# A change to a kernel

A Trainium2 kernel in raw Bass. Each change is traced through the code before it is run; then its result is given, and at the end why.

## The inputs

From the reference program:

~~~python
kernel_name = 'mk_seq_preln_d1_jaxref_r8_daf3a8'
~~~

The reference program's inputs, by name, type and shape:

~~~text
L0_attn_x: float32 [1, 2048, 256]
L0_attn_global_tokens: float32 [1, 16, 256]
L0_attn_ln_scale: float32 [256]
L0_attn_ln_bias: float32 [256]
L0_attn_Wq: float32 [256, 256]
L0_attn_Wk: float32 [256, 256]
L0_attn_Wv: float32 [256, 256]
L0_attn_Wo: float32 [256, 256]
L0_ffn_gate_w: float32 [64, 256]
L0_ffn_w_gate: float32 [64, 176, 256]
L0_ffn_w_up: float32 [64, 176, 256]
L0_ffn_w_down: float32 [64, 256, 176]
L0_ffn_sh_gate: float32 [352, 256]
L0_ffn_sh_up: float32 [352, 256]
L0_ffn_sh_down: float32 [256, 352]
~~~

## The kernel

This version passes the check below. Parts that the changes do not touch are left out, as marked.

~~~python
from contextlib import ExitStack
import concourse.bass as bass
from concourse import mybir
F32 = mybir.dt.float32
BF16 = mybir.dt.bfloat16
I32 = mybir.dt.int32
U32 = mybir.dt.uint32
ALU = mybir.AluOpType
ACT = mybir.ActivationFunctionType
AX = mybir.AxisListType
P = 128
T, D = 2048, 256
NT = T // P
DC = D // P
H, HD, G, WIN = 16, 16, 16, 32
BLK = 64
NB = P // BLK
WK = WIN + BLK
NK = WK + G
RG = 4
NJ = H // RG
HV = HD + 1
EX, TOPK, F, FS = 64, 6, 176, 352
CAP = 2 * ((T * TOPK + EX - 1) // EX)
MAIN = 256
TPE = CAP // P
FT = F - P
W1C = 2 * P + 64 + FT
META = D
ROW = 272
ZW = 2176
LN_EPS = 1e-5
SM_SCALE = float(HD) ** -0.5
NEG = -1e30
BIG = 1 << 15
UN = 4
SG = 512
class Step:
    def __init__(self, off, i=None, coef=0):
        self.off, self.i, self.coef = off, i, coef
    def __add__(self, n):
        return Step(self.off + n, self.i, self.coef)
    def __sub__(self, n):
        return self + -n
    def times(self, per, n=0):
        const = per * self.off + n
        return const if self.i is None else self.i * (per * self.coef) + const
    def turn(self, per, n=0, ring=UN):
        const = per * (self.off // ring) + n
        return const if self.i is None else self.i * (per * self.coef // ring) + const
    @property
    def slot(self):
        return self.off % UN
    @property
    def odd(self):
        return self.off % 2
    def first(self, n=1):
        return self.i is None and self.off < n
def build(nc, x, glob, ln_s, ln_b, wq, wk, wv, wo, gate, w1, w2, shg, shu, shd, out):
    rows = nc.dram_tensor("expert_rows", (EX * CAP, ROW), F32, kind="Internal").ap()
    acc_a = nc.dram_tensor("acc_a", (T + CAP, D), F32, kind="Internal").ap()
    acc_b = nc.dram_tensor("acc_b", (T + CAP, D), F32, kind="Internal").ap()
    with ExitStack() as ctx:
        def sb(name, shape, dt=F32):
            return ctx.enter_context(nc.sbuf_tensor(name, shape, dt))
        def sem(name):
            return ctx.enter_context(nc.semaphore(name))
        def sem2(name, n=2):
            return [sem(f"{name}{j}") for j in range(n)]
        PS = ctx.enter_context(nc.psum_tensor("PS", [P, 8, 512], F32))
        passed = sem("passed")
        def hold(e, sm, value):
            e.wait_ge(sm, value)
            if not isinstance(value, int):
                e.sem_inc(passed, 1)
        ident = sb("ident", [P, P])
        tri = sb("tri", [P, P], BF16)
        ones = sb("ones", [P, P], BF16)
        mask = sb("mask", [P, 2, NB, NK])
        parity = sb("parity", [P, 2])
        iota_e = sb("iota_e", [P, EX])
        token1 = sb("token1", [P, NT])
        spare1 = sb("spare1", [P, TPE])
        lns = sb("lns", [P, 2, DC])
        gT = sb("gT", [P, DC, G])
        wq_s, wk_s, wv_s, wo_s = (sb(n, [P, DC, D]) for n in ("wq_s", "wk_s", "wv_s", "wo_s"))
        gate_s = sb("gate_s", [P, DC, EX])
        shg_s = sb("shg_s", [P, DC, FS])
        shu_s = sb("shu_s", [P, DC, FS])
        shd_s = sb("shd_s", [P, 3, D])
        XA = sb("XA", [P, NT, D])
        XN = sb("XN", [P, 2, D])
# ... lines 93 to 106 left out
        QT = sb("QT", [P, 2, DC, NB, 2, BLK])
        KW = sb("KW", [P, 2, DC, NB, NK])
        VS = sb("VS", [P, 2, H, HV])
        VW = sb("VW", [P, 2, NB, H, HV])
        SM = sb("SM", [P, 2, H, NK])
        smax = sb("smax", [P, H])
        PT = sb("PT", [P, 2, NJ, P])
        rden = sb("rden", [P, H])
        AO = sb("AO", [P, 2, D])
        AOT = sb("AOT", [P, 2, DC, P])
        X1 = sb("X1", [P, NT, D])
        XR = sb("XR", [P, 2, ROW])
        X2T = sb("X2T", [P, 2, DC, P])
        X2all = sb("X2all", [P, DC, T])
        gmax = sb("gmax", [P, 1])
        gexp = sb("gexp", [P, EX])
        gsum = sb("gsum", [P, 1])
        ginv = sb("ginv", [P, 1])
# ... lines 125 to 129 left out
        hotp = sb("hotp", [P, TOPK, EX])
        M = sb("M", [P, EX], BF16)
        Macc = sb("Macc", [P, EX], BF16)
        place = sb("place", [P, EX])
        over = sb("over", [P, TOPK])
        slotf = sb("slotf", [P, 2, TOPK])
        slot = sb("slot", [P, 2, TOPK], I32)
        cmaxf = sb("cmaxf", [P, 1])
        cmax = sb("cmax", [P, 1], I32)
        SS = sb("SS", [P, 2, SG])
        SH = sb("SH", [P, 3, SG])
        W1 = sb("W1", [P, UN, DC, W1C])
        W2 = sb("W2", [P, UN, 2, D])
        XG = sb("XG", [P, UN, 2, ROW])
        XET = sb("XET", [P, 2, DC, MAIN])
        hit = sb("hit", [P, 2, TOPK])
        wsel = sb("wsel", [P, UN, 2])
        lost = sb("lost", [P, 2])
        dest = sb("dest", [P, UN, 2], I32)
        SL = sb("SL", [P, 2, 2, MAIN])
        HE = sb("HE", [P, 2, 2, MAIN])
        YE = sb("YE", [P, UN, 2, D])
        zero = sb("zero", [P, ZW])
        w_loaded = sem("w_loaded")
        sh_loaded = sem("sh_loaded")
        init_done = sem("init_done")
        dconst = sem("dconst")
        zero_ready, rows_zeroed = sem("zero_ready"), sem2("rows_zeroed", TPE)
        glob_done, glob_evac = sem("glob_done"), sem("glob_evac")
        x_loaded = sem2("x_loaded", 4)
        dve_0 = sem("dve_0")
        dve_b, dve_c, dve_d = sem("dve_b"), sem("dve_c"), sem("dve_d")
        pool_d = sem("pool_d")
        norm_ready = sem("norm_ready")
# ... lines 164 to 173 left out
        aot_done, aot_evac = sem("aot_done"), sem("aot_evac")
        wo_done, x1_ready, x2_ready = sem("wo_done"), sem("x1_ready"), sem("x2_ready")
        x2t_evac = sem("x2t_evac")
        gate_done, gmax_ready, gexp_ready = sem("gate_done"), sem("gmax_ready"), sem("gexp_ready")
        row_ready = sem("row_ready")
        m_ready, pos_done, pos_evac = sem("m_ready"), sem("pos_done"), sem("pos_evac")
        slot_ready, slot_stored = sem("slot_ready"), sem2("slot_stored")
        cnt_done, cmax_ready = sem("cnt_done"), sem("cmax_ready")
        routed = sem("routed")
        sh_done, sh_silu, sh_mul = sem("sh_done"), sem("sh_silu"), sem("sh_mul")
        shd_done, sh_add = sem("shd_done"), sem("sh_add")
        a_ready, b_ready = sem("a_ready"), sem("b_ready")
        ew_loaded = sem2("ew_loaded", UN)
        idx_ready = sem("idx_ready")
# ... lines 188 to 199 left out
        AOT_ps = PS[:, 4, 0:D].rearrange("p (c q) -> p c q", c=DC)
        X2T_ps = PS[:, 4, D:2 * D].rearrange("p (c q) -> p c q", c=DC)
        XT_ps = PS[:, 5, 0:D].rearrange("p (c q) -> p c q", c=DC)
        V_ps = PS[:, 5, D:2 * D]
        O_ps = PS[:, 5, 0:H * HV].rearrange("p (h v) -> p h v", h=H)
        WO_ps = PS[:, 6, 0:D]
        gate_ps = PS[:, 6, D:D + EX]
        pos_ps = PS[:, 6, D + EX:D + 2 * EX]
        cnt_ps = PS[:, 6, D + 2 * EX:D + 3 * EX]
        Q_ps = PS[:, 7, 0:D].rearrange("p (c q) -> p c q", c=DC)
        K_ps = PS[:, 7, D:2 * D].rearrange("p (c q) -> p c q", c=DC)
        def steps(engine, step):
            for j in range(PEEL):
                step(Step(j))
            with engine.Fori(0, (NT - PEEL) // 2) as i:
                step(Step(PEEL, i, 2))
                step(Step(PEEL + 1, i, 2))
            for j in range(3):
                step(Step(NT + j))
        def in_flight(engine, step):
            for j in range(UN):
                step(Step(j))
            with engine.Fori(0, EX // UN - 2) as i:
                for j in range(UN):
                    step(Step(UN + j, i, UN))
            for j in range(UN):
                step(Step(EX - UN + j))
        def has(e):
            return e.i is not None or 0 <= e.off < EX
        def has_a(s):
            return s.i is not None or s.off < NT
        def has_b(s):
            return s.i is not None or 1 <= s.off <= NT
        def has_c(s):
            return s.i is not None or 2 <= s.off <= NT + 1
        def has_d(s):
            return s.i is not None or s.off >= 3
        TAIL = (4, 7)
        NP = 11
        NW = 8
        PEEL = 6
        NBS, NC, ND, NE = 3, 12, 11, 3
        ctx.enter_context(nc.allow_low_precision(reason="whole numbers up to 16"))
        block = ctx.enter_context(nc.Block())
        @block.sync
        def _(sp):
            for q in range(4):
                n = NT // 4
                sp.dma_start(X1[:, q * n:(q + 1) * n, :], x[q * n * P:(q + 1) * n * P, :].rearrange("(t p) d -> p t d", p=P))\
                  .then_inc(x_loaded[q], 16)
            chunk = "(c p) n -> p c n"
            sp.dma_start(lns[:, 0, :], ln_s).then_inc(w_loaded, 16)
# ... lines 252 to 254 left out
            sp.dma_start(shg_s[:, :, :], shg.rearrange(chunk, p=P)).then_inc(sh_loaded, 16)
            def weights(e, j):
                sp.dma_start(W1[:, j], w1[bass.ds(e, 1)].rearrange("e p c n -> p (e c) n")).then_inc(ew_loaded[j], 16)
                sp.dma_start(W2[:, j, 0, :], w2[bass.ds(e, 1), 0:P].rearrange("e p n -> p (e n)")).then_inc(ew_loaded[j], 16)
                sp.dma_start(W2[0:FT, j, 1, :], w2[bass.ds(e, 1), P:F].rearrange("e p n -> p (e n)")).then_inc(ew_loaded[j], 16)
            slots = rows.rearrange("(e t p) r -> e p t r", t=TPE, p=P)
            def expert_rows(e, j, first, nt):
                sp.dma_start(XG[:, j, 0:nt, :], slots[bass.ds(e, 1), :, first:first + nt, :].rearrange("e p t r -> p (e t) r"))\
                  .then_inc(xg_loaded[j], 16)
            sp.wait_ge(dconst, 1)
            for j in range(UN):
                weights(j, j)
            def step(s):
                if has_a(s):
                    hold(sp, v_evac, s.times(1, 1))
                    if not s.first(2):
                        hold(sp, pv_done, s.times(RG, -RG))
                    sp.dma_start(VW[WIN:WK, s.odd, 0], VS[0:BLK, s.odd]).then_inc(vw_loaded[s.odd], 16)
                    sp.dma_start(VW[0:WK, s.odd, 1], VS[BLK - WIN:P, s.odd]).then_inc(vw_loaded[s.odd], 16)
                    if not s.first():
                        sp.dma_start(VW[0:WIN, s.odd, 0], VS[P - WIN:P, 1 - s.odd]).then_inc(vw_loaded[s.odd], 16)
            steps(sp, step)
            n0 = MAIN // P
            sp.wait_ge(routed, 1)
            for j in range(UN):
                expert_rows(j, j, 0, n0)
            for g in range(T // SG):
                n = SG // P
# ... lines 283 to 310 left out
        def _(pe):
            pe.wait_ge(w_loaded, 16 * NW)
            pe.wait_ge(init_done, 1)
            for c in range(DC):
                for d in range(DC):
# ... lines 316 to 321 left out
            def scores(b):
                pe.wait_ge(qk_evac, b.times(1, 1))
                if not b.first():
                    pe.wait_ge(pt_evac, b.times(RG))
                for half in range(2):
                    for c in range(DC):
                        for k in range(NB):
                            for g in (2 * half, 2 * half + 1):
                                r = slice(32 * g, 32 * g + 32)
                                mm = pe.matmul(S_ps[:, g, NB * c + k, :],
                                               QT[r, b.odd, c, k].rearrange("p e q -> p (e q)"),
                                               KW[r, b.odd, c, k, :], start=True, stop=True)
                    mm.then_inc(s_done, 1)
            def step(s):
                a, b, c, d = s, s - 1, s - 2, s - 3
                if has_b(s):
                    scores(b)
                if has_c(s):
                    pe.wait_ge(ao_ready, c.times(1, 1))
                    for k in range(DC):
                        mm = pe.transpose(AOT_ps[:, k, :], AO[:, c.odd, k * P:(k + 1) * P], ident[:, :])
                if has_d(s):
                    pe.wait_ge(x2_ready, d.times(1, 1))
                    for k in range(DC):
                        mm = pe.transpose(X2T_ps[:, k, :], XR[:, d.odd, k * P:(k + 1) * P], ident[:, :])
                if has_c(s) or has_d(s):
                    mm.then_inc(aot_done, 1)
                if has_a(s):
                    pe.wait_ge(xn_ready, a.times(1, 1))
                    if s.first():
                        pe.wait_ge(glob_evac, 1)
                    if not s.first():
                        pe.wait_ge(v_evac, a.times(1))
                    for k in range(DC):
                        mm = pe.transpose(XT_ps[:, k, :], XN[:, a.odd, k * P:(k + 1) * P], ident[:, :])
                    mm.then_inc(xt_done, 1)
                if has_c(s):
                    pe.wait_ge(aot_evac, c.times(1, 1))
                    if not c.first(2):
                        pe.wait_ge(slot_ready, c.times(1, -1))
                    for k in range(DC):
                        mm = pe.matmul(WO_ps, AOT[:, c.odd, k, :], wo_s[:, k, :], start=(k == 0), stop=(k == DC - 1))
                    mm.then_inc(wo_done, 1)
                if has_a(s):
                    pe.wait_ge(xt_evac, a.times(1, 1))
                    if not s.first():
# ... lines 368 to 373 left out
                    mm.then_inc(qk_done, 1)
                    for m in range(DC):
                        mm = pe.matmul(V_ps, xnT[:, a.odd, m, :], wv_s[:, m, :], start=(m == 0), stop=(m == DC - 1))
                    mm.then_inc(v_done, 1)
                if has_d(s):
                    pe.wait_ge(x2t_evac, d.times(1, 1))
                    if has_c(s):
                        pe.wait_ge(x1_ready, c.times(1, 1))
                    else:
                        pe.wait_ge(slot_ready, d.times(1))
                    for k in range(DC):
                        mm = pe.matmul(gate_ps, X2T[:, d.odd, k, :], gate_s[:, k, :], start=(k == 0), stop=(k == DC - 1))
                    mm.then_inc(gate_done, 1)
                if has_b(s):
                    def transposes(n):
                        pe.wait_ge(exp_ready, b.times(RG, 1 + n))
                        for k in range(NJ):
                            mm = pe.transpose(PT_ps[:, n, k, :], SM[:, b.odd, NJ * n + k, :], ident[:, :])
                        mm.then_inc(pt_done, 1)
                    def values(n):
                        pe.wait_ge(pt_evac, b.times(RG, n + 1))
                        if n == 0:
                            lo = 48 * (b.off // 2) + 48 - (0 if b.odd else 16)
                            pe.wait_ge(vw_loaded[b.odd], lo if b.i is None else b.i * 48 + lo)
                            pe.wait_ge(v_evac, min(b.off + 2, NT) if b.i is None else b.times(1, 2))
                        for k in range(DC):
                            for e in range(2):
# ... lines 401 to 410 left out
                if has_d(s):
                    pe.wait_ge(m_ready, d.times(1, 1))
                    pe.wait_ge(gexp_ready, d.times(1, 1))
                    pe.matmul(pos_ps, tri[:, :], M[:, :], start=True, stop=False)
                    pe.matmul(pos_ps, ones[:, :], Macc[:, :], start=False, stop=True).then_inc(pos_done, 1)
            steps(pe, step)
            pe.wait_ge(slot_ready, NT)
            pe.matmul(cnt_ps, ones[:, :], Macc[:, :], start=True, stop=True).then_inc(cnt_done, 1)
            pe.wait_ge(sh_loaded, 16 * 4)
            def shared(g):
                for f in range(3):
                    fw = min(P, FS - f * P)
                    n = 3 * 1
                    if g.first() and f < 2:
                        pass
                    else:
                        pe.wait_ge(sh_mul, g.times(3, f - 1))
                    par = f % 2
                    for u, w in enumerate((shg_s, shu_s)):
                        for d in range(DC):
                            mm = pe.matmul(PS[0:fw, 2 * par + u, :], w[:, d, f * P:f * P + fw],
                                           X2all[:, d, bass.ds(g.times(SG), SG)], start=(d == 0), stop=(d == DC - 1))
                    mm.then_inc(sh_done, 1)
                pe.wait_ge(sh_mul, g.times(3, 3))
                for t in range(SG // P):
                    if not (g.first() and t < 2):
                        pe.wait_ge(sh_add, g.times(SG // P, t - 1))
                    for f in range(3):
                        fw = min(P, FS - f * P)
                        mm = pe.matmul(PS[:, 4 + t % 2, 0:D], SH[0:fw, f, t * P:(t + 1) * P], shd_s[0:fw, f, :],
                                       start=(f == 0), stop=(f == 2))
                    mm.then_inc(shd_done, 1)
# ... lines 443 to 447 left out
            most = pe.value_load(cmax[0:1, 0:1], min_val=0, max_val=T)
            def experts(base, nt):
                n = nt * P
                def rows_t(e):
                    pe.wait_ge(xg_loaded[e.slot], e.turn(16, 16 + base * 16 // UN))
                    if base or not e.first(2):
                        pe.wait_ge(et_evac, e.times(1, base - 1))
                    for t in range(nt):
                        for d in range(DC):
                            mm = pe.transpose(PS[:, e.odd, d * MAIN + t * P:d * MAIN + (t + 1) * P],
                                              XG[:, e.slot, t, d * P:(d + 1) * P], ident[:, :])
                    mm.then_inc(et_done, 1)
                def hidden(e):
                    j, q = e.slot, e.odd
                    pe.wait_ge(ew_loaded[j], e.turn(48, 48 + base * 48 // UN))
                    pe.wait_ge(et_evac, e.times(1, base + 1))
                    if base or not e.first(2):
# ... lines 465 to 474 left out
                def down(e):
# ... lines 476 to 484 left out
                    mm.then_inc(dn_done, 1)
                def step(e):
                    if has(e + 1):
                        hidden(e + 1)
                    if has(e + 2):
                        rows_t(e + 2)
                    down(e)
# ... lines 492 to 501 left out
        @block.scalar
        def _(act):
            act.dma_start(shu_s[:, :, :], shu.rearrange("(c p) n -> p c n", p=P)).then_inc(sh_loaded, 16)
            act.dma_start(shd_s[:, 0:2, :], shd[0:2 * P, :].rearrange("(c p) n -> p c n", p=P)).then_inc(sh_loaded, 16)
            act.dma_start(shd_s[0:FS - 2 * P, 2, :], shd[2 * P:FS, :]).then_inc(sh_loaded, 16)
            act.wait_ge(zero_ready, 1)
            for q in range(4):
                act.wait_ge(x_loaded[q], 16)
            halves = rows.rearrange("(e t h r) w -> t h e (r w)", t=TPE, h=2, r=P // 2)
            for t in range(TPE):
                for h in range(2):
                    act.dma_start(halves[t, h].rearrange("e (n w) -> e n w", w=ZW),
                                  zero[h * EX:(h + 1) * EX, :].unsqueeze(1).broadcast_to([EX, P // 2 * ROW // ZW, ZW]))\
                       .then_inc(rows_zeroed[t], 16)
            na = (T + CAP) // P * D // 4
            act.dma_start(acc_a.rearrange("(p n) d -> p (n d)", p=P).rearrange("p (n w) -> p n w", w=na),
                          zero[:, 0:na].unsqueeze(1).broadcast_to([P, 4, na])).then_inc(a_ready, 16)
            act.dma_start(acc_b[T:T + CAP, :].rearrange("(p n) d -> p (n d)", p=P), zero[:, 0:CAP // P * D])\
               .then_inc(b_ready, 16)
            act.wait_ge(w_loaded, 16 * NW)
            act.wait_ge(dconst, 2)
            act.wait_ge(glob_done, 1)
            gk = PS[:, 6, 0:DC * G].rearrange("p (c g) -> p c g", c=DC)
# ... lines 525 to 529 left out
            def normalise(a):
                t = bass.ds(a.times(1), 1)
                if not a.first(2):
                    act.wait_ge(xt_done, a.times(1, -1))
                act.activation(XN[:, a.odd, :], XA[:, t, :].rearrange("p t d -> p (t d)"), ACT.Identity,
                               bias=nmean2[:, t], scale=rstd2[:, t]).then_inc(xn_ready, 1)
            def exps(b, g):
                act.wait_ge(max_ready, b.times(2, g // 2 + 1))
                for k in range(NJ):
                    h = NJ * g + k
                    i = act.activation(SM[:, b.odd, h], SM[:, b.odd, h], ACT.Exp, bias=smax[:, h:h + 1])
                i.then_inc(exp_ready, 1)
            def step(s):
                a, b, c, d = s, s - 1, s - 2, s - 3
                if has_a(s):
# ... lines 545 to 550 left out
                if has_d(s):
                    act.wait_ge(aot_done, d.times(1, 2))
                    act.copy(X2T[:, d.odd], X2T_ps)
                    act.copy(X2all[:, :, bass.ds(d.times(P), P)], X2T_ps).then_inc(x2t_evac, 1)
                if has_a(s):
                    act.wait_ge(xt_done, a.times(1, 1))
# ... lines 557 to 566 left out
                if has_a(s):
# ... lines 568 to 580 left out
                    if not s.first(2):
                        p = a - 1
                        lo = 48 * (p.off // 2) + 48 - (0 if p.odd else 16)
                        act.wait_ge(vw_loaded[p.odd], lo if p.i is None else p.i * 48 + lo)
                    act.copy(VS[:, a.odd, :, 0:HD], V_ps.rearrange("p (h v) -> p h v", h=H)).then_inc(v_evac, 1)
                def gate_exp():
                    act.wait_ge(gmax_ready, d.times(1, 1))
                    act.activation(gexp[:, :], gate_ps, ACT.Exp, bias=gmax[:, 0:1],
                                   accum_out=gsum[:, 0:1]).then_inc(gexp_ready, 1)
# ... lines 590 to 599 left out
                if has_d(s):
                    act.wait_ge(pos_done, d.times(1, 1))
                    if not d.first():
                        act.wait_ge(slot_ready, d.times(1))
                    act.copy(place[:, :], pos_ps).then_inc(pos_evac, 1)
            act.wait_ge(norm_ready, 1)
            steps(act, step)
            def shared(g):
                for f in range(3):
                    fw = min(P, FS - f * P)
                    act.wait_ge(sh_done, g.times(3, f + 1))
                    if not (g.first() and f < 2):
                        act.wait_ge(sh_mul, g.times(3, f - 1))
                    act.activation(SS[0:fw, f % 2, :], PS[0:fw, 2 * (f % 2), :], ACT.Silu).then_inc(sh_silu, 1)
# ... lines 614 to 636 left out
                def step(e):
                    if has(e + 1):
                        silus(e + 1)
                    weighted(e)
# ... lines 641 to 649 left out
        def _(dve):
# ... lines 651 to 664 left out
                def __init__(self, sem, s, per, base=0):
                    self.sem, self.s, self.per, self.n, self.base = sem, s, per, 0, base
# ... lines 667 to 674 left out
                def end(self):
                    assert self.n == self.per, (self.n, self.per)
# ... lines 677 to 688 left out
            for t in range(NT):
                if t % (NT // 4) == 0:
                    dve.wait_ge(x_loaded[t // (NT // 4)], 16)
                dve.bn_stats(stats[:, t, :], X1[:, t, :]).then_inc(stat1, 1)
            dve.wait_ge(stat1, NT)
# ... lines 694 to 708 left out
            dve.scalar_tensor_tensor(out=nmean2[:, :], in0=mv2[:, :, 0], scalar=-1.0, in1=rstd2[:, :],
                                     op0=ALU.mult, op1=ALU.mult).then_inc(norm_ready, 1)
            def layernorm(link, dst, src):
                link(dve.bn_stats(stats3[:, :], src), held=True)
                link(dve.bn_aggr(mv3[:, :], stats3[:, :]))
                v, y, t, b = nv[:, 0:1], ny[:, 0:1], nt_[:, 0:1], ni[:, 0:1]
                link(dve.tensor_scalar(v, mv3[:, 1:2], LN_EPS, None, ALU.add))
                link(dve.tensor_scalar(b, v.bitcast(I32), 1, None, ALU.logical_shift_right))
                link(dve.tensor_scalar(y.bitcast(I32), b, -1.0, float(0x5F3759DF), ALU.mult, ALU.add))
                link(dve.tensor_scalar(v, v, -0.5, None, ALU.mult))
                for k in range(3):
                    link(dve.scalar_tensor_tensor(out=t, in0=y, scalar=v, in1=y, op0=ALU.mult, op1=ALU.mult))
                    link(dve.scalar_tensor_tensor(out=rstd3[:, :] if k == 2 else y, in0=t, scalar=1.5, in1=y,
                                                  op0=ALU.add, op1=ALU.mult))
                return dve.tensor_scalar(dst, src, mv3[:, 0:1], rstd3[:, 0:1], ALU.subtract, ALU.mult)
            def split(v):
                return v.rearrange("p (c k) n -> p c k n", c=DC)
            def softmax_half(link, b, k):
                mk = mask[:, 0 if b.first() else 1]
                dve.wait_ge(s_done, b.times(2, k + 1))
                if k == 0 and not b.first(2):
                    dve.wait_ge(pt_done, b.times(RG, -RG))
                for gg in range(2):
                    i = dve.scalar_tensor_tensor(out=split(SM_v[:, b.odd, 2 * k + gg]), in0=split(S_ps[:, 2 * k + gg]),
                                                 scalar=SM_SCALE, in1=mk.unsqueeze(1).broadcast_to([P, DC, NB, NK]),
                                                 op0=ALU.mult, op1=ALU.add)
                    if gg:
                        i.then_inc(s_read, 1)
                    else:
                        link(i)
                dve.wait_ge(s_read, b.times(2, k + 1))
                if k == 0 and not b.first():
                    dve.wait_ge(exp_ready, b.times(RG))
                h = slice(8 * k, 8 * k + 8)
                dve.tensor_reduce(smax[:, h], SM[:, b.odd, h, :], AX.X, ALU.max, negate=True).then_inc(max_ready, 1)
            def signal(ins, sm, s):
                ins.then_inc(sm, 1)
                dve.wait_ge(sm, s.times(1, 1))
            def step(s):
                b, c, d = s - 1, s - 2, s - 3
                lb = Chain(dve_b, b, NBS)
                lc = Chain(dve_c, c, NC)
                ld = Chain(dve_d, d, ND)
                if has_b(s):
                    softmax_half(lb, b, 0)
                    softmax_half(lb, b, 1)
                if has_c(s):
                    xr = XR[:, c.odd, :]
                    dve.wait_ge(wo_done, c.times(1, 1))
                    dve.wait_ge(res_ready, 4)
                    x1 = X1[:, bass.ds(c.times(1), 1), :].rearrange("p t d -> p (t d)")
                    dve.tensor_tensor(x1, WO_ps, x1, ALU.add).then_inc(x1_ready, 1)
                    hold(dve, x1_ready, c.times(1, 1))
                    if not c.first(2):
                        hold(dve, slot_stored[c.odd], c.turn(96, ring=2))
                    signal(layernorm(lc, xr[:, 0:D], x1), x2_ready, c)
                    lc.end()
                if has_d(s):
                    xr = XR[:, d.odd, :]
                    dve.wait_ge(gate_done, d.times(1, 1))
                    signal(dve.tensor_reduce(gmax[:, :], gate_ps, AX.X, ALU.max, negate=True), gmax_ready, d)
                    dve.wait_ge(gexp_ready, d.times(1, 1))
                    ld(dve.reciprocal(ginv[:, :], gsum[:, :]))
                    ld(dve.tensor_scalar(gexp[:, :], gexp[:, :], ginv[:, 0:1], None, ALU.mult), held=True)
                    ld(dve.max(top[:, :], gexp[:, :]), held=True)
                    ld(dve.max_index(topi[:, :], top[:, :], gexp[:, :]))
                    idx, wts = (xr[:, META + k * TOPK:META + (k + 1) * TOPK] for k in range(2))
                    ld(dve.tensor_copy(idx, topi[:, 0:TOPK]))
                    if not d.first():
                        dve.wait_ge(slot_ready, d.times(1))
                    ld(dve.tensor_scalar(slotf[:, d.odd, :], idx, float(CAP), -float(BIG * (CAP - 1)), ALU.mult, ALU.add))
                    ld(dve.tensor_tensor(hot[:, :, :], iota_e[:, :].unsqueeze(1).broadcast_to([P, TOPK, EX]),
                                         idx.unsqueeze(2).broadcast_to([P, TOPK, EX]), ALU.is_equal))
                    signal(dve.tensor_reduce(M[:, :], hot[:, :, :].rearrange("p k e -> p e k"), AX.X, ALU.add),
                           m_ready, d)
                    ld(dve.tensor_reduce(wsum[:, :], top[:, 0:TOPK], AX.X, ALU.add))
                    ld(dve.tensor_scalar(wsum[:, :], wsum[:, :], 1e-20, None, ALU.add))
                    ld(dve.reciprocal(winv[:, :], wsum[:, :]))
                    ld(dve.tensor_scalar(wts, top[:, 0:TOPK], winv[:, 0:1], None, ALU.mult))
                    signal(dve.tensor_copy(xr[:, META + 2 * TOPK:META + 2 * TOPK + 1], token1[:, bass.ds(d.times(1), 1)]),
                           row_ready, d)
                if has_b(s):
                    dve.wait_ge(pv_done, b.times(RG, RG))
                    if not b.first(2):
                        dve.wait_ge(aot_done, b.times(1, -1))
                    lb(dve.reciprocal(rden[:, :], O_ps[:, :, HD]))
                    signal(dve.tensor_tensor(AO[:, b.odd, :].rearrange("p (h v) -> p h v", h=H), O_ps[:, :, 0:HD],
                                             rden[:, :].unsqueeze(2).broadcast_to([P, H, HD]), ALU.mult), ao_ready, b)
                    lb.end()
                if has_d(s):
                    ld.end()
            steps(dve, step)
            dve.wait_ge(cnt_done, 1)
            dve.tensor_reduce(cmaxf[:, :], cnt_ps, AX.X, ALU.max).then_inc(dconst, 1)
            dve.wait_ge(dconst, 3)
            dve.tensor_copy(cmax[:, :], cmaxf[:, :]).then_inc(cmax_ready, 1)
            def shared(g):
                for f in range(3):
                    fw = min(P, FS - f * P)
                    dve.wait_ge(sh_silu, g.times(3, f + 1))
                    if not g.first() and f == 0:
                        dve.wait_ge(shd_done, g.times(SG // P))
                    dve.tensor_tensor(SH[0:fw, f, :], SS[0:fw, f % 2, :], PS[0:fw, 2 * (f % 2) + 1, :],
                                      ALU.mult).then_inc(sh_mul, 1)
                for t in range(SG // P):
                    dve.wait_ge(shd_done, g.times(SG // P, t + 1))
                    x1 = X1[:, bass.ds(g.times(SG // P, t), 1), :].rearrange("p t d -> p (t d)")
                    dve.tensor_tensor(x1, PS[:, 4 + t % 2, 0:D], x1, ALU.add).then_inc(sh_add, 1)
            shared(Step(0))
            with dve.Fori(0, T // SG - 1) as i:
# ... lines 819 to 821 left out
            def experts(base, nt, first):
                n = nt * P
                def choices(e):
                    j = e.slot
                    link = Chain(dve_e, e, NE, base * NE)
                    dve.wait_ge(xg_loaded[j], e.turn(16, 16 + base // UN * 16))
                    if base or not e.first(UN):
                        dve.wait_ge(y_stored[j], e.turn(16 * nt, base // UN * 32))
                    idx, wts = (XG[:, j, 0:nt, META + k * TOPK:META + (k + 1) * TOPK] for k in range(2))
                    token = XG[:, j, 0:nt, META + 2 * TOPK]
                    hh = hit[:, 0:nt, :]
                    link(dve.scalar_tensor_tensor(out=hh, in0=idx, scalar=iota_e[:, bass.ds(e.times(1), 1)], in1=wts,
                                                  op0=ALU.is_equal, op1=ALU.mult))
                    link(dve.tensor_reduce(wsel[:, j, 0:nt], hh, AX.X, ALU.add))
                    link(dve.scalar_tensor_tensor(out=lost[:, 0:nt], in0=token, scalar=0.0, in1=spare1[:, first:first + nt],
                                                  op0=ALU.is_equal, op1=ALU.mult))
                    dve.scalar_tensor_tensor(out=dest[:, j, 0:nt], in0=lost[:, 0:nt], scalar=-1.0, in1=token,
                                             op0=ALU.add, op1=ALU.add).then_inc(idx_ready, 1)
                    link.end()
                def rows_t(e):
                    dve.wait_ge(et_done, e.times(1, base + 1))
                    if base or not e.first(2):
                        dve.wait_ge(gt_done, e.times(1, base - 1))
                    dve.tensor_copy(XET[:, e.odd, :, 0:n],
                                    PS[:, e.odd, :].rearrange("p (c n) -> p c n", c=DC)[:, :, 0:n]).then_inc(et_evac, 1)
                def products(e):
# ... lines 848 to 854 left out
                    dve.tensor_tensor(HE[0:FT, q, 1, 0:n], SL[0:FT, q, 1, 0:n], PS[64:64 + FT, TAIL[q], 0:n], ALU.mult)\
                       .then_inc(h_ready, 1)
                def step(e):
                    if has(e + 1):
                        products(e + 1)
                    if has(e + 2):
                        rows_t(e + 2)
                    if has(e + 1):
                        choices(e + 1)
# ... lines 864 to 875 left out
        def _(pool):
            count = [0]
            def link(ins):
                count[0] += 1
                ins.then_inc(cst, 1)
                pool.wait_ge(cst, count[0])
# ... lines 882 to 893 left out
                                                pattern=[[1, WK]], channel_multiplier=-1))
                        link(pool.affine_select(out=mk, in_=mk, compare_op=ALU.is_ge, fill=NEG, base=WIN,
                                                pattern=[[-1, WK]], channel_multiplier=1))
            link(pool.memset(mask[:, 0, 0, 0:WIN], NEG))
            link(pool.iota(iota_e[:, :], pattern=[[1, EX]], base=0, channel_multiplier=0,
                           allow_small_or_imprecise_dtypes=True))
            link(pool.iota(token1[:, :], pattern=[[P, NT]], base=1, channel_multiplier=1,
                           allow_small_or_imprecise_dtypes=True))
            pool.iota(spare1[:, :], pattern=[[P, TPE]], base=T + 1, channel_multiplier=1,
                      allow_small_or_imprecise_dtypes=True).then_inc(init_done, 1)
            for q in range(4):
                n = NT // 4
                pool.wait_ge(xa_ready, n * (q + 1))
                pool.tensor_tensor(X1[:, q * n:(q + 1) * n, :], X1[:, q * n:(q + 1) * n, :], XA[:, q * n:(q + 1) * n, :],
                                   ALU.add).then_inc(res_ready, 1)
            class PoolChain:
                def __init__(self, d):
                    self.d, self.n = d, 0
                def __call__(self, ins):
                    self.n += 1
                    ins.then_inc(pool_d, 1)
                    hold(pool, pool_d, self.d.times(NP, self.n))
            def step(s):
                if has_d(s):
                    d = s - 3
                    hold(pool, pos_evac, d.times(1, 1))
                    lp = PoolChain(d)
                    lp(pool.tensor_tensor(hotp[:, :, :], hot[:, :, :],
                                          place[:, :].unsqueeze(1).broadcast_to([P, TOPK, EX]), ALU.mult))
                    lp(pool.tensor_tensor(Macc[:, :], Macc[:, :], M[:, :], ALU.add))
                    w = EX // 2
                    while w:
                        lp(pool.tensor_tensor(hotp[:, :, 0:w], hotp[:, :, 0:w], hotp[:, :, w:2 * w], ALU.add))
                        w //= 2
                    pos = hotp[:, :, 0]
                    lp(pool.tensor_scalar(over[:, :], pos, float(BIG), float(BIG * (CAP - 1)), ALU.mult, ALU.max))
                    lp(pool.tensor_tensor(over[:, :], over[:, :], pos, ALU.add))
                    lp(pool.tensor_tensor(over[:, :], over[:, :], slotf[:, d.odd, :], ALU.add))
                    if not d.first(2):
                        hold(pool, slot_stored[d.odd], d.turn(96, ring=2))
                    pool.tensor_copy(slot[:, d.odd, :], over[:, :]).then_inc(slot_ready, 1)
                    hold(pool, slot_ready, d.times(1, 1))
                    assert lp.n == NP
                    if d.first(TPE):
                        pool.wait_ge(rows_zeroed[d.off], 32)
                    hold(pool, row_ready, d.times(1, 1))
                    for k in range(TOPK):
                        pool.indirect_dma_start(rows, bass.IndirectOffsetOnAxis(ap=slot[:, d.odd, k:k + 1], axis=0),
                                                XR[:, d.odd, :], None, bounds_check=EX * CAP - 1,
                                                oob_is_err=False).then_inc(slot_stored[d.odd], 16)
            steps(pool, step)
            for t in range(2):
                pool.wait_ge(slot_stored[t], 96 * NT // 2)
            pool.sem_inc(routed, 1)
            pool.wait_ge(cmax_ready, 1)
            most = pool.value_load(cmax[0:1, 0:1], min_val=0, max_val=T)
            def added(e, target, nt, base):
                for t in range(nt):
                    pool.indirect_dma_start(target, bass.IndirectOffsetOnAxis(ap=dest[:, e.slot, t:t + 1], axis=0),
                                            YE[:, e.slot, t, :], None, bounds_check=T + CAP - 1, oob_is_err=True,
                                            compute_op=ALU.add).then_inc(y_stored[e.slot], 16)
            def main(e):
                hold(pool, y_ready, e.times(1, 1))
# ... lines 957 to 962 left out
            def rest(e):
                hold(pool, y_ready, e.times(1, EX + 1))
                hold(pool, idx_ready, e.times(1, EX + 1))
                if not e.first():
                    before = e - 1
                    hold(pool, y_stored[before.slot], before.turn(16 * n1, 16 * n1 + 16 * n0 * EX // UN))
                added(e, acc_a, n1, EX)
# ... lines 970 to 983 left out
            pool.dma_start(out.rearrange("(q r) d -> q (r d)", r=8), acc_a[0:T, :].rearrange("(q r) d -> q (r d)", r=8),
                           accum_op=ALU.add, max_dma_last_dim=8192).then_inc(out_summed, 16)
            pool.wait_ge(out_summed, 16)
def kernel(**inputs):
# ... lines 988 to 1010 left out
    for name, v in data:
        v = _np.ascontiguousarray(v)
        arrays[f"in_{name}"] = v
        args.append(nc.dram_tensor(f"in_{name}", v.shape, _mybir.dt.from_np(v.dtype), kind="ExternalInput").ap())
    args.append(nc.dram_tensor("out", (T, D), F32, kind="ExternalOutput").ap())
# ... lines 1016 to 1019 left out
~~~

## The check

Each version is built for the chip and then run in the instruction-level simulator with its race detector on. The run must end, and the outputs must be finite and agree with the reference within bounds. A version can fail by a data race, a semaphore race, a deadlock, NaN or inf, wrong values, a read of memory that it has not written, or a refusal by the build. The simulator fills memory that was never written with NaN and refuses most reads of bytes that still belong to an earlier tile.

## Change 1, to the kernel above

~~~diff
--- before.py
+++ after.py
@@ -29,6 +29,7 @@
 META = D
 ROW = 272
 ZW = 2176
+ZN = EX * CAP * ROW // (P * ZW)
 LN_EPS = 1e-5
 SM_SCALE = float(HD) ** -0.5
 NEG = -1e30
@@ -115,7 +116,7 @@
         AO = sb("AO", [P, 2, D])
         AOT = sb("AOT", [P, 2, DC, P])
         X1 = sb("X1", [P, NT, D])
-        XR = sb("XR", [P, 2, ROW])
+        XR = sb("XR", [P, UN, ROW])
         X2T = sb("X2T", [P, 2, DC, P])
         X2all = sb("X2all", [P, DC, T])
         gmax = sb("gmax", [P, 1])
@@ -133,7 +134,7 @@
         place = sb("place", [P, EX])
         over = sb("over", [P, TOPK])
         slotf = sb("slotf", [P, 2, TOPK])
-        slot = sb("slot", [P, 2, TOPK], I32)
+        slot = sb("slot", [P, UN, TOPK], I32)
         cmaxf = sb("cmaxf", [P, 1])
         cmax = sb("cmax", [P, 1], I32)
         SS = sb("SS", [P, 2, SG])
@@ -154,7 +155,7 @@
         sh_loaded = sem("sh_loaded")
         init_done = sem("init_done")
         dconst = sem("dconst")
-        zero_ready, rows_zeroed = sem("zero_ready"), sem2("rows_zeroed", TPE)
+        zero_ready, rows_zeroed = sem("zero_ready"), sem("rows_zeroed")
         glob_done, glob_evac = sem("glob_done"), sem("glob_evac")
         x_loaded = sem2("x_loaded", 4)
         dve_0 = sem("dve_0")
@@ -177,7 +178,7 @@
         gate_done, gmax_ready, gexp_ready = sem("gate_done"), sem("gmax_ready"), sem("gexp_ready")
         row_ready = sem("row_ready")
         m_ready, pos_done, pos_evac = sem("m_ready"), sem("pos_done"), sem("pos_evac")
-        slot_ready, slot_stored = sem("slot_ready"), sem2("slot_stored")
+        slot_ready, slot_stored = sem("slot_ready"), sem2("slot_stored", UN)
         cnt_done, cmax_ready = sem("cnt_done"), sem("cmax_ready")
         routed = sem("routed")
         sh_done, sh_silu, sh_mul = sem("sh_done"), sem("sh_silu"), sem("sh_mul")
@@ -203,19 +204,14 @@
         V_ps = PS[:, 5, D:2 * D]
         O_ps = PS[:, 5, 0:H * HV].rearrange("p (h v) -> p h v", h=H)
         WO_ps = PS[:, 6, 0:D]
-        gate_ps = PS[:, 6, D:D + EX]
-        pos_ps = PS[:, 6, D + EX:D + 2 * EX]
-        cnt_ps = PS[:, 6, D + 2 * EX:D + 3 * EX]
+        gate_ps = PS[:, 4, 0:EX]
+        pos_ps = PS[:, 4, EX:2 * EX]
+        cnt_ps = PS[:, 4, 2 * EX:3 * EX]
         Q_ps = PS[:, 7, 0:D].rearrange("p (c q) -> p c q", c=DC)
         K_ps = PS[:, 7, D:2 * D].rearrange("p (c q) -> p c q", c=DC)
         def steps(engine, step):
-            for j in range(PEEL):
+            for j in range(NT + 3):
                 step(Step(j))
-            with engine.Fori(0, (NT - PEEL) // 2) as i:
-                step(Step(PEEL, i, 2))
-                step(Step(PEEL + 1, i, 2))
-            for j in range(3):
-                step(Step(NT + j))
         def in_flight(engine, step):
             for j in range(UN):
                 step(Step(j))
@@ -237,7 +233,6 @@
         TAIL = (4, 7)
         NP = 11
         NW = 8
-        PEEL = 6
         NBS, NC, ND, NE = 3, 12, 11, 3
         ctx.enter_context(nc.allow_low_precision(reason="whole numbers up to 16"))
         block = ctx.enter_context(nc.Block())
@@ -261,9 +256,12 @@
             def expert_rows(e, j, first, nt):
                 sp.dma_start(XG[:, j, 0:nt, :], slots[bass.ds(e, 1), :, first:first + nt, :].rearrange("e p t r -> p (e t) r"))\
                   .then_inc(xg_loaded[j], 16)
-            sp.wait_ge(dconst, 1)
-            for j in range(UN):
-                weights(j, j)
+            pieces = rows.rearrange("(p n) r -> p (n r)", p=P)
+            def zeros(first, n):
+                for k in range(first, first + n):
+                    sp.dma_start(pieces[:, k * ZW:(k + 1) * ZW], zero[:, :]).then_inc(rows_zeroed, 16)
+            sp.wait_ge(zero_ready, 1)
+            zeros(0, ZN // 2)
             def step(s):
                 if has_a(s):
                     hold(sp, v_evac, s.times(1, 1))
@@ -273,6 +271,12 @@
                     sp.dma_start(VW[0:WK, s.odd, 1], VS[BLK - WIN:P, s.odd]).then_inc(vw_loaded[s.odd], 16)
                     if not s.first():
                         sp.dma_start(VW[0:WIN, s.odd, 0], VS[P - WIN:P, 1 - s.odd]).then_inc(vw_loaded[s.odd], 16)
+                if s.off < 2:
+                    zeros(ZN // 2 + s.off * (ZN // 4), ZN // 4)
+                if s.off == 2:
+                    sp.wait_ge(dconst, 1)
+                    for j in range(UN):
+                        weights(j, j)
             steps(sp, step)
             n0 = MAIN // P
             sp.wait_ge(routed, 1)
@@ -336,6 +340,8 @@
                 a, b, c, d = s, s - 1, s - 2, s - 3
                 if has_b(s):
                     scores(b)
+                if s.i is not None or s.off >= 4:
+                    pe.wait_ge(pos_evac, d.times(1))
                 if has_c(s):
                     pe.wait_ge(ao_ready, c.times(1, 1))
                     for k in range(DC):
@@ -343,7 +349,7 @@
                 if has_d(s):
                     pe.wait_ge(x2_ready, d.times(1, 1))
                     for k in range(DC):
-                        mm = pe.transpose(X2T_ps[:, k, :], XR[:, d.odd, k * P:(k + 1) * P], ident[:, :])
+                        mm = pe.transpose(X2T_ps[:, k, :], XR[:, d.slot, k * P:(k + 1) * P], ident[:, :])
                 if has_c(s) or has_d(s):
                     mm.then_inc(aot_done, 1)
                 if has_a(s):
@@ -357,8 +363,8 @@
                     mm.then_inc(xt_done, 1)
                 if has_c(s):
                     pe.wait_ge(aot_evac, c.times(1, 1))
-                    if not c.first(2):
-                        pe.wait_ge(slot_ready, c.times(1, -1))
+                    if not c.first():
+                        pe.wait_ge(x1_ready, c.times(1))
                     for k in range(DC):
                         mm = pe.matmul(WO_ps, AOT[:, c.odd, k, :], wo_s[:, k, :], start=(k == 0), stop=(k == DC - 1))
                     mm.then_inc(wo_done, 1)
@@ -377,10 +383,6 @@
                     mm.then_inc(v_done, 1)
                 if has_d(s):
                     pe.wait_ge(x2t_evac, d.times(1, 1))
-                    if has_c(s):
-                        pe.wait_ge(x1_ready, c.times(1, 1))
-                    else:
-                        pe.wait_ge(slot_ready, d.times(1))
                     for k in range(DC):
                         mm = pe.matmul(gate_ps, X2T[:, d.odd, k, :], gate_s[:, k, :], start=(k == 0), stop=(k == DC - 1))
                     mm.then_inc(gate_done, 1)
@@ -505,14 +507,6 @@
             act.dma_start(shd_s[:, 0:2, :], shd[0:2 * P, :].rearrange("(c p) n -> p c n", p=P)).then_inc(sh_loaded, 16)
             act.dma_start(shd_s[0:FS - 2 * P, 2, :], shd[2 * P:FS, :]).then_inc(sh_loaded, 16)
             act.wait_ge(zero_ready, 1)
-            for q in range(4):
-                act.wait_ge(x_loaded[q], 16)
-            halves = rows.rearrange("(e t h r) w -> t h e (r w)", t=TPE, h=2, r=P // 2)
-            for t in range(TPE):
-                for h in range(2):
-                    act.dma_start(halves[t, h].rearrange("e (n w) -> e n w", w=ZW),
-                                  zero[h * EX:(h + 1) * EX, :].unsqueeze(1).broadcast_to([EX, P // 2 * ROW // ZW, ZW]))\
-                       .then_inc(rows_zeroed[t], 16)
             na = (T + CAP) // P * D // 4
             act.dma_start(acc_a.rearrange("(p n) d -> p (n d)", p=P).rearrange("p (n w) -> p n w", w=na),
                           zero[:, 0:na].unsqueeze(1).broadcast_to([P, 4, na])).then_inc(a_ready, 16)
@@ -753,18 +747,18 @@
                     softmax_half(lb, b, 0)
                     softmax_half(lb, b, 1)
                 if has_c(s):
-                    xr = XR[:, c.odd, :]
+                    xr = XR[:, c.slot, :]
                     dve.wait_ge(wo_done, c.times(1, 1))
                     dve.wait_ge(res_ready, 4)
                     x1 = X1[:, bass.ds(c.times(1), 1), :].rearrange("p t d -> p (t d)")
                     dve.tensor_tensor(x1, WO_ps, x1, ALU.add).then_inc(x1_ready, 1)
                     hold(dve, x1_ready, c.times(1, 1))
-                    if not c.first(2):
-                        hold(dve, slot_stored[c.odd], c.turn(96, ring=2))
+                    if not c.first(UN):
+                        hold(dve, slot_stored[c.slot], c.turn(96))
                     signal(layernorm(lc, xr[:, 0:D], x1), x2_ready, c)
                     lc.end()
                 if has_d(s):
-                    xr = XR[:, d.odd, :]
+                    xr = XR[:, d.slot, :]
                     dve.wait_ge(gate_done, d.times(1, 1))
                     signal(dve.tensor_reduce(gmax[:, :], gate_ps, AX.X, ALU.max, negate=True), gmax_ready, d)
                     dve.wait_ge(gexp_ready, d.times(1, 1))
@@ -929,21 +923,21 @@
                     lp(pool.tensor_scalar(over[:, :], pos, float(BIG), float(BIG * (CAP - 1)), ALU.mult, ALU.max))
                     lp(pool.tensor_tensor(over[:, :], over[:, :], pos, ALU.add))
                     lp(pool.tensor_tensor(over[:, :], over[:, :], slotf[:, d.odd, :], ALU.add))
-                    if not d.first(2):
-                        hold(pool, slot_stored[d.odd], d.turn(96, ring=2))
-                    pool.tensor_copy(slot[:, d.odd, :], over[:, :]).then_inc(slot_ready, 1)
+                    if not d.first(UN):
+                        hold(pool, slot_stored[d.slot], d.turn(96))
+                    pool.tensor_copy(slot[:, d.slot, :], over[:, :]).then_inc(slot_ready, 1)
                     hold(pool, slot_ready, d.times(1, 1))
                     assert lp.n == NP
-                    if d.first(TPE):
-                        pool.wait_ge(rows_zeroed[d.off], 32)
+                    if d.first():
+                        pool.wait_ge(rows_zeroed, 16 * ZN)
                     hold(pool, row_ready, d.times(1, 1))
                     for k in range(TOPK):
-                        pool.indirect_dma_start(rows, bass.IndirectOffsetOnAxis(ap=slot[:, d.odd, k:k + 1], axis=0),
-                                                XR[:, d.odd, :], None, bounds_check=EX * CAP - 1,
-                                                oob_is_err=False).then_inc(slot_stored[d.odd], 16)
+                        pool.indirect_dma_start(rows, bass.IndirectOffsetOnAxis(ap=slot[:, d.slot, k:k + 1], axis=0),
+                                                XR[:, d.slot, :], None, bounds_check=EX * CAP - 1,
+                                                oob_is_err=False).then_inc(slot_stored[d.slot], 16)
             steps(pool, step)
-            for t in range(2):
-                pool.wait_ge(slot_stored[t], 96 * NT // 2)
+            for t in range(UN):
+                pool.wait_ge(slot_stored[t], 96 * NT // UN)
             pool.sem_inc(routed, 1)
             pool.wait_ge(cmax_ready, 1)
             most = pool.value_load(cmax[0:1, 0:1], min_val=0, max_val=T)
~~~

### Trace

1. The hunks in order.
 - New constant `ZN`. `XR` and `slot` grow from 2 to `UN`=4 slots. `rows_zeroed` becomes one semaphore, `slot_stored` becomes four.
 - `gate_ps`, `pos_ps`, `cnt_ps` move from bank 6 to bank 4, columns 0:64, 64:128, 128:192.
 - `steps` is fully unrolled and `PEEL` goes.
 - SP zeroes `rows` in pieces (12 before the steps, 6 in step 0, 6 in step 1). The weight prefetch moves to step 2.
 - PE gains `wait_ge(pos_evac, d.times(1))` from step 4. WO waits `x1_ready` c instead of `slot_ready` c-1. The gate matmul loses its `x1_ready`/`slot_ready` wait.
 - ACT loses the `x_loaded` waits and its zeroing of `rows`.
 - DVE and Pool index `XR`, `slot`, `slot_stored` by `.slot` with `turn(96)`. Pool waits `rows_zeroed` once at 16*ZN and drains four semaphores.

2. Sizes. CAP = 2*(12351//64) = 384. `rows` has 24576*272 = 6684672 elements, and P*ZW = 278528, so ZN = 24 exactly. Pieces issued: 12 + 6 + 6 = 24. Per partition 192 rows * 272 = 52224 = 24*2176, so the last slice ends exactly at the edge. The wait is 384 = 24*16, the full count, so no partial completion can meet it. Only one value is waited for.

3. SBUF grows by 2176 B for `XR` and 48 B for `slot`. The printed buffers come to about 186 KB per partition, and the omitted ones seem to be small; the usable size is about 208 KiB. Semaphores: minus two, plus two. Space is not a concern.

4. Does the unrolled `steps` differ from the loop? It runs offs 0..18. `has_a` holds to 15, `has_b` for 1..16, `has_c` for 2..17, `has_d` for 3..18. All values become ints, so `hold` no longer increments `passed`, which no printed line waits on. For b=15, `lo` = 48*7+48 = 384, and the odd `vw_loaded` gets 8*48 = 384. For b=14, `lo` = 368, and the even one gets 32+7*48 = 368. `min(b.off + 2, NT)` gives 16 at b=15, and `v_evac` ends at 16. Consistent.

5. Can the SP order deadlock? Step 0 waits `v_evac` 1, then issues pieces 12..17; step 1 waits `v_evac` 2, then pieces 18..23. Pool needs 384 only at d=0, after `slot_ready` 1 has been raised. `v_evac` 2 needs PE and ACT steps 0 and 1, none of which waits on Pool's stores. Step 2 waits `v_evac` 3 and `pv_done` 4, then `dconst` 1; the next stages need only `vw_loaded`, already issued above the weights. Nothing before the experts waits on `ew_loaded`. No cycle.

6. Could tile 0's stores overlap the zeroing in DRAM? These DMA writes have no order by queue, but Pool waits for all 24 completions before any `indirect_dma_start`, and later stores follow that wait. SP reads `rows` after `routed`, which follows 96*16//4 = 384 on each `slot_stored`; each slot gets 4 tiles * 96 = 384. Covered.

7. XR ring. c=4 uses slot 0: `turn(96)` = 96*(4//4) = 96, all six stores of tile 0. c=7: slot 3, 96. c=15: slot 3, 96*3 = 288, from tiles 3, 7, 11. Tile 4's stores cannot feed the count for c=4, since they need `row_ready` 5, which follows that DVE wait. PE's transpose of slot 0 is finished too: stores of tile 0 follow `pos_evac` 1, after PE's later matmul, and matmuls complete in order. Pool's `slot` reuse has the same counts. `slotf` stays at two slots, written after `slot_ready` d and so after Pool's previous read. The pad columns of `XR` (269..271) are written in omitted lines, if at all; whether that fill covers four slots is not visible.

8. Bank 4 now has five named views. Trace step 3 (c=1, d=0). PE transposes AOT and X2T, then increments `aot_done` to 2. WO waits `aot_evac` 2 and gate waits `x2t_evac` 1, so both halves have been read before the gate matmul writes over AOT_ps. DVE reduces `gate_ps`, then ACT reads it after `gmax_ready`. PE's pos pair waits `m_ready` 1 and `gexp_ready` 1, so both readers are done. ACT reads `pos_ps` after `pos_done`.
 Step 4: `scores(3)` come first, then `pos_evac` >= 1, then transposes into bank 4. Step 10: `pos_evac` >= 7, tile 6 evacuated. Step 3 itself has no such wait, but its only prior tenant is step 2's AOT, drained at step 2's `aot_evac` 1. Step 18: no AOT; step 17's was drained at its WO. The added wait closes the cross-step gap.

9. Written bits in bank 4. The Trainium skill's PSUM page says `first_mm` clears bits over the whole bank in the quadrants written. Does one group cut another open? Gate's two matmuls are consecutive in `start`/`stop`, pos's two likewise; the transposes do not accumulate. No group is open when another starts.

10. The removed `slot_ready` c-1 equalled d, and also ordered `Macc`. Does the pos matmul for d still see Pool's addition for d-1? DVE performs `dve.wait_ge(slot_ready, d.times(1))` before the reduce that raises `m_ready`, and PE waits `m_ready` d+1. So d=5 implies `slot_ready` >= 5, with `Macc` holding tiles 0..4. The same wait protects `M` and `hot` from early overwriting. In the other direction Pool updates `Macc` after `pos_evac` d+1.

11. WO in bank 6: `x1_ready` >= c says DVE has read tile c-1. At c=0 the old tenant is `gk`, closed by `glob_evac` in step 0. Nothing else printed uses bank 6 in the steps.

12. Does `pos_evac` cause a cycle? PE step 4 needs ACT's end of step 3, which needs `pos_done` 1 from PE step 3. At d>=1 ACT also needs `slot_ready` d, from Pool at tile d-1, itself dependent on `pos_evac` d and the earlier tile's `row_ready`. DVE raises that in the preceding step. All point backwards.

13. Tail: `cnt_ps` is now in bank 4, and `shared(0)` writes bank 4 at t=0 without a `sh_add` wait. Could it collide with DVE's reduce of `cnt_ps`? PE first waits `sh_mul` 3; DVE raises those only after `dve.wait_ge(dconst, 3)`, which follows the completed reduce. Ordered. The cnt matmul follows `slot_ready` 16 and hence the last pos evacuation.

14. ACT without `x_loaded`: printed ACT reads of `XA` follow `norm_ready`, which follows all of DVE's `x_loaded` waits. Who writes `XA` and raises `xa_ready` is omitted; an ACT read of `X1` there would be the one exposure. The printed Pool line overwrites `X1` on `xa_ready` alone, so that semaphore must already follow DVE's `bn_stats`, which points to cover by DVE's waits.

15. Weighing: no printed line leaves an unordered access or a wrong count. The riskiest new access is the sharing of bank 4 across steps, closed by `pe.wait_ge(pos_evac, d.times(1))`, with the tail closed by `pe.wait_ge(sh_mul, g.times(3, 3))`. Residual doubt sits in the omitted pad fill of `XR` and the writer of `XA`. The forecast is that this version passes.

Verdict before the run: it passes the check (chance of passing: 87 in 100).

### Result

The version passed the check. It also gave the right result on a Trainium2 chip.

## Why change 1 passed

A near version produced NaN or inf:

~~~text
NonfiniteError: expert_rows has 12240 nan elements, 17.578125%
~~~

From that version to this one (the hunks that bear on the fault; 5 others are left out):

~~~diff
--- before.py
+++ after.py
@@ -29,5 +29,6 @@
 META = D
 ROW = 272
-ZW = 1216
+ZW = 2176
+ZN = EX * CAP * ROW // (P * ZW)
 LN_EPS = 1e-5
 SM_SCALE = float(HD) ** -0.5
@@ -158,5 +156,5 @@
         init_done = sem("init_done")
         dconst = sem("dconst")
-        zero_ready = sem("zero_ready")
+        zero_ready, rows_zeroed = sem("zero_ready"), sem("rows_zeroed")
         glob_done, glob_evac = sem("glob_done"), sem("glob_evac")
         x_loaded = sem2("x_loaded", 4)
@@ -259,7 +257,10 @@
                 sp.dma_start(XG[:, j, 0:nt, :], slots[bass.ds(e, 1), :, first:first + nt, :].rearrange("e p t r -> p (e t) r"))\
                   .then_inc(xg_loaded[j], 16)
-            sp.wait_ge(dconst, 1)
-            for j in range(UN):
-                weights(j, j)
+            pieces = rows.rearrange("(p n) r -> p (n r)", p=P)
+            def zeros(first, n):
+                for k in range(first, first + n):
+                    sp.dma_start(pieces[:, k * ZW:(k + 1) * ZW], zero[:, :]).then_inc(rows_zeroed, 16)
+            sp.wait_ge(zero_ready, 1)
+            zeros(0, ZN // 2)
             def step(s):
                 if has_a(s):
@@ -271,4 +272,10 @@
                     if not s.first():
                         sp.dma_start(VW[0:WIN, s.odd, 0], VS[P - WIN:P, 1 - s.odd]).then_inc(vw_loaded[s.odd], 16)
+                if s.off < 2:
+                    zeros(ZN // 2 + s.off * (ZN // 4), ZN // 4)
+                if s.off == 2:
+                    sp.wait_ge(dconst, 1)
+                    for j in range(UN):
+                        weights(j, j)
             steps(sp, step)
             n0 = MAIN // P
@@ -825,15 +823,13 @@
                         dve.wait_ge(y_stored[j], e.turn(16 * nt, base // UN * 32))
                     idx, wts = (XG[:, j, 0:nt, META + k * TOPK:META + (k + 1) * TOPK] for k in range(2))
-                    token = XG[:, j, 0:nt, META + 2 * TOPK].bitcast(I32)
-                    mine = (bass.ds(e.times(1), 1), slice(first, first + nt))
+                    token = XG[:, j, 0:nt, META + 2 * TOPK]
                     hh = hit[:, 0:nt, :]
                     link(dve.scalar_tensor_tensor(out=hh, in0=idx, scalar=iota_e[:, bass.ds(e.times(1), 1)], in1=wts,
                                                   op0=ALU.is_equal, op1=ALU.mult))
                     link(dve.tensor_reduce(wsel[:, j, 0:nt], hh, AX.X, ALU.add))
-                    link(dve.tensor_tensor(kept[:, 0:nt], token, filled[:, mine[0], mine[1]].rearrange("p e t -> p (e t)"),
-                                           ALU.bitwise_and))
-                    dve.tensor_tensor(dest[:, j, 0:nt], kept[:, 0:nt],
-                                      unfilled[:, mine[0], mine[1]].rearrange("p e t -> p (e t)"),
-                                      ALU.bitwise_or).then_inc(idx_ready, 1)
+                    link(dve.scalar_tensor_tensor(out=lost[:, 0:nt], in0=token, scalar=0.0, in1=spare1[:, first:first + nt],
+                                                  op0=ALU.is_equal, op1=ALU.mult))
+                    dve.scalar_tensor_tensor(out=dest[:, j, 0:nt], in0=lost[:, 0:nt], scalar=-1.0, in1=token,
+                                             op0=ALU.add, op1=ALU.add).then_inc(idx_ready, 1)
                     link.end()
                 def rows_t(e):
@@ -933,4 +929,6 @@
                     hold(pool, slot_ready, d.times(1, 1))
                     assert lp.n == NP
+                    if d.first():
+                        pool.wait_ge(rows_zeroed, 16 * ZN)
                     hold(pool, row_ready, d.times(1, 1))
                     for k in range(TOPK):
~~~

The easiest break is in `rows`. Routing scatters tokens into the expert regions, but `expert_rows` loads all 256 first rows of an expert, filled or not. The near version issues no zeroing of `rows`. Its message fits exactly: 12240 / 0.17578125 = 69632 = 256 × 272 elements, one load, and 12240 = 45 × 272, so 45 whole rows no store had reached. Which expert is not named.

Its masks `filled` and `unfilled` altered only the destination, so they did not stop the load from meeting unwritten rows. The rule, from the check's description, is that unwritten memory holds NaN.

Here SP issues 12 + 6 + 6 = 24 = `ZN` pieces of `ZW` = 2176. They cover 52224 elements per partition, all of `rows`. `pool.wait_ge(rows_zeroed, 16 * ZN)` waits for 384, every increment there is, before the first scatter. The Trainium skill's DMA page says the same queue does not order two DMAs and only the full count means the data landed, so this wait also keeps a late zero from erasing a token's row. The zero also serves `lost`, which tests `token` against 0.0.

From one step to the next, the tenants of the shared bank 4 are kept apart by `pe.wait_ge(pos_evac, d.times(1))`. What happens without that line is not run.

The trace in hindsight. The forecast was right. Steps 2 and 6 decided the near version's risk: 24 pieces cover `rows`, and 384 is awaited before any scatter. They weighed size and order, not NaN from unwritten rows by name. Step 8 closed bank 4. 

Steps 3, 7 and 14 leaned on left-out lines: the remaining buffers, the fill of `XR` columns 269 to 271, and the writer of `XA`. The pass settles that the build found space, and that neither the pad nor the missing `x_loaded` waits on ACT trips the simulator. The reported chip run gave the right result too.

To carry over. When zeroing of a sparsely scattered DRAM buffer is moved or re-cut, check that the pieces cover every row later loaded, and that each scatter or load follows a wait for the full completion count of the pieces whose rows it can touch.
